# A change to a kernel

A Trainium2 kernel in raw Bass. Each change is traced through the code before it is run; then its result is given, and at the end why.

## The inputs

The reference program's inputs, by name, type and shape:

~~~text
L0_attn_x: float32 [16, 512, 256]
L0_attn_ln1_g: float32 [256]
L0_attn_ln1_b: float32 [256]
L0_attn_ln2_g: float32 [256]
L0_attn_ln2_b: float32 [256]
L0_attn_W_qkv: float32 [256, 768]
L0_attn_W_O: float32 [256, 256]
L0_attn_b_O: float32 [256]
L0_attn_W_ug: float32 [256, 384]
L0_attn_b_ug: float32 [384]
L0_attn_B_w: float32 [256, 128]
L0_attn_A: float32 [128]
L0_attn_C_w: float32 [128, 256]
L0_attn_mlp_W1: float32 [256, 1024]
L0_attn_mlp_b1: float32 [1024]
L0_attn_mlp_W2: float32 [1024, 256]
L0_attn_mlp_b2: float32 [256]
L0_ffn_gate_w: float32 [256, 8]
L0_ffn_dense_1_w: float32 [8, 1024, 256]
L0_ffn_dense_1_b: float32 [8, 1024]
L0_ffn_dense_2_w: float32 [8, 256, 512]
L0_ffn_dense_2_b: float32 [8, 256]
L0_c: float32 [16, 256]
L0_wmod: float32 [256, 1536]
~~~

## The kernel

This version passes the check below. Parts that the changes do not touch are left out, as marked.

~~~python
import math
from contextlib import ExitStack
import concourse.bass as bass
from concourse import mybir
ALU = mybir.AluOpType
ACT = mybir.ActivationFunctionType
AX = mybir.AxisListType
F32 = mybir.dt.float32
F16 = mybir.dt.float16
BF16 = mybir.dt.bfloat16
I32 = mybir.dt.int32
U32 = mybir.dt.uint32
P = 128
D = 256
KD = D // P
L = 512
TT = L // P
# ... lines 18 to 25 left out
E = 8
F = 512
FC = F // P
# ... lines 29 to 35 stand in the diff
BLANK = 3 * ROWS
class Counter:
    def __init__(self, sem, per):
        self.sem, self.per = sem, per
    def at(self, i, n):
        return max(i * self.per + n, 0) if isinstance(i, int) else i * self.per + n
# ... lines 42 to 44 left out
    def sb(self, name, shape, dt=F32):
        return self.ctx.enter_context(self.nc.sbuf_tensor(self.phase + name, shape, dt))
    def ps(self, name, shape, dt=F32):
        return self.ctx.enter_context(self.nc.psum_tensor(self.phase + name, shape, dt))
    def counter(self, name, per=1):
        return Counter(self.ctx.enter_context(self.nc.semaphore(self.phase + name)), per)
def wait_alone(eng, sem, value, passed):
    eng.wait_ge(sem, value).then_inc(passed.sem, 1)
def seed_inverse_root(dve, sig, i, n, var, v, y):
    dve.tensor_scalar(v, var, EPS, None, ALU.add).then_inc(sig.sem, 1)
    dve.wait_ge(sig.sem, sig.at(i, n + 1))
    dve.tensor_scalar(y.bitcast(I32), v.bitcast(I32), 1, None, ALU.logical_shift_right).then_inc(sig.sem, 1)
    dve.wait_ge(sig.sem, sig.at(i, n + 2))
    dve.tensor_scalar(y.bitcast(I32), y.bitcast(I32), -1.0, float(0x5F3759DF), ALU.mult, ALU.add
                      ).then_inc(sig.sem, 1)
def refine_inverse_root(pool, sig, i, n, v, y, a, passed):
    for _ in range(3):
        for op in (lambda: pool.tensor_tensor(a, y, y, ALU.mult),
                   lambda: pool.tensor_tensor(a, a, v, ALU.mult),
                   lambda: pool.tensor_scalar(a, a, -0.5, 1.5, ALU.mult, ALU.add),
                   lambda: pool.tensor_tensor(y, y, a, ALU.mult)):
            op().then_inc(sig.sem, 1)
            n += 1
            wait_alone(pool, sig.sem, sig.at(i, n), passed)
def inverse_root(dve, sig, i, var, v, y, a):
    n = 0
    steps = [lambda: dve.tensor_scalar(v, var, EPS, None, ALU.add),
             lambda: dve.tensor_scalar(y.bitcast(I32), v.bitcast(I32), 1, None, ALU.logical_shift_right),
             lambda: dve.tensor_scalar(y.bitcast(I32), y.bitcast(I32), -1.0, float(0x5F3759DF), ALU.mult, ALU.add),
             lambda: dve.tensor_scalar(v, v, -0.5, None, ALU.mult)]
    for _ in range(3):
        steps += [lambda: dve.tensor_tensor(a, y, y, ALU.mult),
                  lambda: dve.tensor_tensor(a, a, v, ALU.mult),
                  lambda: dve.scalar_tensor_tensor(out=y, in0=a, scalar=1.5, in1=y, op0=ALU.add, op1=ALU.mult)]
    for step in steps:
        step().then_inc(sig.sem, 1)
        n += 1
        dve.wait_ge(sig.sem, sig.at(i, n))
# ... lines 83 to 86 left out
class Startup:
    def __init__(self, nc, ctx, din, w, scratch, out, n_rows, banks):
        self.din, self.w, self.scratch, self.out, self.n_rows, self.pm = din, w, scratch, out, n_rows, banks
        self.NB = din["cT"].shape[2]
# ... lines 91 to 100 left out
        self.cT = m.sb("cT", [P, KD, self.NB])
        self.th = m.sb("th", [P, KD, self.NB])
        self.sc = m.sb("sc", [P, KD, self.NB])
        self.mod = m.sb("mod", [self.NB, 6 * D])
# ... lines 105 to 110 left out
        self.parts = m.sb("parts", [1, 3, 3, D], BF16)
# ... lines 112 to 126 stand in the diff
        self.made = m.counter("made")
# ... lines 128 to 136 left out
    def load_modulation(self, act):
        act.dma_start(self.cT[:], self.din["cT"]).then_inc(self.c_in.sem, 16)
        src = self.din["wmod"].rearrange("(k p) n -> p k n", p=P)
# ... lines 140 to 142 left out
    def load_job(self, sp, j):
        _, src, plus = self.jobs[j]
# ... lines 145 to 147 left out
    def load_vectors(self, sp):
        w, din = self.w, self.din
        for dst, src in ((w["g1"], din["ln1_g"]), (w["b1"], din["ln1_b"]), (w["bu"], din["b_u"]), (w["A"], din["A"]),
                         (w["g2"], din["ln2_g"]), (w["b2"], din["ln2_b"]), (w["mb1"], din["mlp_b1"])):
# ... lines 152 to 156 left out
        sp.dma_start(self.scratch["mod"][:, 0:2 * D], self.mod[:, 0:2 * D]).then_inc(self.mod_out.sem, 16)
    def store_rest(self, sp):
        sp.wait_ge(self.mod_sb.sem, 13)
        sp.dma_start(self.scratch["mod"][:, 2 * D:], self.mod[:, 2 * D:]).then_inc(self.mod_out.sem, 16)
# ... lines 161 to 169 left out
    def store_blanks(self, sp):
        sp.wait_ge(self.blanked.sem, 3)
        queue, out, xs = self.scratch["queue"], self.out, self.scratch["xs"]
        sp.dma_start(queue.rearrange("(p n) d -> p n d", n=BLANK), self.blank[0:queue.shape[0] // BLANK, :, :]
                     ).then_inc(self.blank_out.sem, 16)
        for dst, width in ((xs, 2 * D), (out, D)):
            sp.dma_start(dst[self.n_rows:self.n_rows + ROWS, :].rearrange("(r p) d -> p r d", p=P),
# ... lines 177 to 183 stand in the diff
            act.wait_ge(self.summed.sem, 1)
# ... lines 185 to 187 left out
    def low_part(self, eng, j, done):
        dst = self.jobs[j][0]
# ... lines 190 to 196 stand in the diff
                last = pe.matmul(self.pm[n][0:self.NB, :], self.sc[:, k, :], self.wmod[:, k, n * 512:(n + 1) * 512],
# ... lines 198 to 208 stand in the diff
    def raise_scale(self, dve, half, done):
        scale_ = self.mod[:, (3 * half + 1) * D:(3 * half + 2) * D]
        dve.wait_ge(self.mod_sb.sem, done)
        dve.tensor_scalar(scale_, scale_, 1.0, None, ALU.add).then_inc(self.mod_sb.sem, 1)
    def floor_gate(self, dve, half, done):
        gate_ = self.mod[:, (3 * half + 2) * D:(3 * half + 3) * D]
        dve.wait_ge(self.mod_sb.sem, done)
        dve.tensor_scalar(self.sgn[:], gate_, 0.0, 2.0, ALU.is_ge, ALU.mult).then_inc(self.mod_sb.sem, 1)
        dve.tensor_scalar(self.neg[:], gate_, -1.0, None, ALU.mult).then_inc(self.mod_sb.sem, 1)
        dve.wait_ge(self.mod_sb.sem, done + 2)
# ... lines 219 to 230 left out
    def add_drive(self, dve):
        src = self.stage[2]
# ... lines 233 to 251 left out
    def constants(self, pool):
        n = 0
        def step(ins):
            nonlocal n
            n += 1
            ins.then_inc(self.filled.sem, 1)
            pool.wait_ge(self.filled.sem, n)
        step(pool.memset(self.w["identf"][:], 1.0))
        step(pool.affine_select(out=self.w["identf"][:], in_=self.w["identf"][:], compare_op=ALU.is_equal, fill=0.0,
                                base=0, pattern=[[-1, P]], channel_multiplier=1))
# ... lines 262 to 288 left out
        step(pool.affine_select(out=self.w["pick"][:], in_=self.w["pick"][:], compare_op=ALU.is_equal, fill=0.0,
                                base=0, pattern=[[-1, 4], [0, P]], channel_multiplier=1))
        step(pool.memset(self.w["before"][:], 1.0))
        step(pool.affine_select(out=self.w["before"][:], in_=self.w["before"][:], compare_op=ALU.is_gt, fill=0.0,
                                base=0, pattern=[[1, P]], channel_multiplier=-1))
# ... lines 294 to 302 left out
        pool.sem_inc(self.made.sem, 1)
    def blanks(self, pool):
        pool.memset(self.zeros[:], 0.0).then_inc(self.blanked.sem, 1)
        pool.memset(self.blank[:], 0.0).then_inc(self.blanked.sem, 1)
# ... lines 307 to 325 stand in the diff
        xTh, xTl, V, mx = (w[n] for n in ("xTh", "xTl", "V", "mx"))
        Kt = m.sb("Kt", [P, 2, 2, L], F16)
        Kz = w["Kz"]
        drv = m.sb("drv", [P, L])
        st = m.sb("st", [P, L])
        sth = m.sb("sth", [P, L], F16)
        stl = m.sb("stl", [P, L], F16)
        prob = m.sb("prob", [P, 2, PAIRS * P])
        rden = m.sb("rden", [P, 2, KD, WIN])
        on = m.sb("on", [P, 2, KD, WIN])
# ... lines 336 to 342 stand in the diff
        pm = m.ps("pm", [P, 512])
        maxT = pm[:, 0:P // 2].bitcast(BF16)
        x_bank = k_bank = [sc[:, 0, :], sc[:, 1, :]]
        q_bank = [pj[:, 0, :], pj[:, 1, :]]
        drive_bank = sc[:, 2, :]
        v_bank = [sc[:, 3, :], pj[:, 0, :], pj[:, 1, :], pv[:]]
        gate_bank = [pj[:, 0, :], pj[:, 1, :]]
# ... lines 350 to 359 stand in the diff
        h_kept = m.counter("h_kept", 16)
        xT_mm = m.counter("xT_mm", 2)
# ... lines 362 to 391 left out
        gate_sb = m.counter("gate_sb", 2)
# ... lines 393 to 402 stand in the diff
        steps = range(NW + 3)
# ... lines 404 to 412 left out
        def _(sp):
# ... lines 414 to 416 left out
            def load_tile(b, t):
                sp.dma_start(x[:, t, :], din["x"][bass.ds(b, 1), t * P:(t + 1) * P, :].rearrange(
                    "a p d -> (a p) d")).then_inc(x_in.sem, 16)
# ... lines 420 to 425 stand in the diff
            def body(b, more):
                sp.wait_ge(k_lo.sem, k_lo.at(b, 2))
                for j in range(4):
                    r = slice(32 * j, 32 * j + 32)
# ... lines 430 to 432 left out
                sp.wait_ge(x1_sb.sem, x1_sb.at(b, 0))
# ... lines 434 to 440 left out
                for n, (part, t) in enumerate((("gate", 0), ("gate", 1), ("x", 0), ("gate", 2), ("x", 1), ("gate", 3),
# ... lines 442 to 446 left out
                    if part == "gate":
                        sp.dma_start(scratch["xs"][bass.ds(b * L + t * P, P), D:2 * D], gate
# ... lines 449 to 454 stand in the diff
                sp.dma_start(scratch["x1"][bass.ds(b, 1), :, :].rearrange("a (t p) d -> p (a t) d", p=P),
                             x1[:]).then_inc(x1_out.sem, 16)
# ... lines 457 to 468 left out
            body(0, True)
# ... lines 470 to 477 stand in the diff
        @block.tensor
        def _(pe):
            def transpose_x(b):
                pe.wait_ge(s_norm1.sem, s_norm1.at(b, 4))
                pe.wait_ge(maxed.sem, maxed.at(b, 0))
                for k in range(KD):
# ... lines 484 to 486 left out
                    last.then_inc(xT_mm.sem, 1)
# ... lines 488 to 655 left out
        def _(act):
            def affine(b):
                for k in range(KD):
                    act.wait_ge(xT_mm.sem, xT_mm.at(b, k + 1))
                    if k == 0:
                        act.wait_ge(xT_lo.sem, xT_lo.at(b, 0))
                    act.activation(xTf[:, k, :], x_bank[k], ACT.Identity, bias=w["b1"][:, k:k + 1],
                                   scale=w["g1"][:, k:k + 1]).then_inc(xT_f.sem, 1)
# ... lines 664 to 669 stand in the diff
                    act.copy(Kt[:, 0, c, :], k_bank[c]).then_inc(k_hi.sem, 1)
            def open_gates(b, u):
                act.wait_ge(gate_mm.sem, gate_mm.at(b, u + 1))
                if u == 0:
                    act.wait_ge(x1_sb.sem, x1_sb.at(b, 0))
                act.activation(mix[:, 2 * u:2 * u + 2, :].rearrange("p t d -> p (t d)"), gate_bank[u],
                               ACT.Tanh, scale=0.5).then_inc(gate_sb.sem, 1)
            def body(b, last):
# ... lines 678 to 691 left out
                for s in steps:
                    if 0 <= s - 1 < NW:
                        n = s - 1
                        act.wait_ge(k_scores.sem, k_scores.at(b, n + 1))
                        act.activation(prob[:, n % 2, :].rearrange("p (c j) -> p c j", c=2), sc[:, 2:4, :],
                                       ACT.Exp, scale=SCALE).then_inc(exped.sem, 1)
# ... lines 698 to 702 left out
                    if 0 <= s - 3 < NW:
# ... lines 704 to 709 stand in the diff
# ... lines 710 to 720 left out
# ... lines 721 to 735 stand in the diff
        def layer_norms(dve, b, part):
# ... lines 737 to 741 left out
            if part == 2:
                dve.wait_ge(xT_mm.sem, xT_mm.at(b, 0))
# ... lines 744 to 754 left out
        def _(dve):
# ... lines 756 to 760 left out
            def mix_tokens(b, t):
# ... lines 762 to 764 left out
                dve.scalar_tensor_tensor(out=mix[:, t, :], in0=mix[:, t, :], scalar=1.0, in1=out_bank[t][:, 0:D],
                                         op0=ALU.add, op1=ALU.mult).then_inc(gated.sem, 1)
# ... lines 767 to 770 left out
            def low_keys(b):
                for c in range(2):
                    dve.wait_ge(k_hi.sem, k_hi.at(b, c + 1))
# ... lines 774 to 779 stand in the diff
                for c in range(2):
                    dve.wait_ge(q_hi.sem, q_hi.at(b, 2 * c + 2))
                    for par in range(2):
                        dve.scalar_tensor_tensor(out=Ql[:, c, :, par, :], in0=by_window(q_bank[c]),
                                                 scalar=w["parity"][:, par:par + 1], in1=Qh[:, c, :, par, :],
                                                 op0=ALU.mult, op1=ALU.subtract).then_inc(q_lo.sem, 1)
                if not last:
                    layer_norms(dve, b + 1, 2)
                for s in steps:
# ... lines 789 to 799 left out
                    if 0 <= s - 3 < NW:
# ... lines 801 to 804 left out
                        if n > 1:
# ... lines 806 to 814 stand in the diff
                    if s == 0:
                        dve.wait_ge(drive_sb.sem, drive_sb.at(b, 1))
                        dve.wait_ge(st_lo.sem, st_lo.at(b, 0))
                        dve.tensor_tensor_scan(st[:], w["A"][:, 0:1].to_broadcast([P, L]), drv[:], 0.0, ALU.mult,
                                               ALU.add).then_inc(scanned.sem, 1)
# ... lines 820 to 825 left out
# ... lines 826 to 840 stand in the diff
                                      ALU.mult).then_inc(done.sem, 1)
# ... lines 842 to 845 left out
            dve.wait_ge(s_seed.sem, SEED)
# ... lines 847 to 854 left out
            for n, (i, op) in enumerate(((1, ALU.mult), (0, ALU.add))):
                src = nrm if i == 1 else h
# ... lines 857 to 861 left out
            dve.wait_ge(s_seed.sem, 2 * SEED)
# ... lines 863 to 871 left out
# ... lines 872 to 879 stand in the diff
                pool.tensor_tensor(h[:], nrm[:], shsc[:, 1:2, :].to_broadcast([P, TT, D]), ALU.mult
                                   ).then_inc(s_h.sem, 1)
                pool.wait_ge(s_h.sem, s_h.at(b, 1))
                pool.tensor_tensor(h[:], h[:], shsc[:, 0:1, :].to_broadcast([P, TT, D]), ALU.add
                                   ).then_inc(s_h.sem, 1)
            def body(b, last):
                if not last:
                    inverse_deviation(b + 1, 0)
# ... lines 888 to 905 stand in the diff
            start.constants(pool)
# ... lines 907 to 915 stand in the diff
HB = 4
POOLED = (0, 1, 2, 3)
def mlp(nc, din, w, x_w, scratch, out, NB, keep, capacity):
# ... lines 919 to 933 stand in the diff
        hd = [m.sb(n, [P, FMC, L], F16) for n in ("hidh", "hidl")]
        stage = m.sb("stage", [P, PIECE])
        piece = expert_pieces(din, x_w, stage)
        x2 = m.sb("x2", [P, TT, D])
        h2 = m.sb("h2", [P, TT, D])
# ... lines 939 to 957 left out
# ... lines 958 to 970 stand in the diff
# ... lines 971 to 980 left out
        s_h2 = m.counter("s_h2", TT)
# ... lines 982 to 1004 left out
        def half(ap, t):
            return ap[:, t % 2, 0:D]
        def rows_of(ap, b):
            return ap[bass.ds(b, 1), :, :].rearrange("a (t p) d -> p (a t) d", p=P)
        def token_rows(ap, b, lo, hi):
# ... lines 1010 to 1021 stand in the diff
                sp.wait_ge(x2_sb.sem, x2_sb.at(b, 0))
                sp.dma_start(xb[:], rows_of(scratch["x1"], b)).then_inc(xb_in.sem, 16)
                sp.dma_start(x[:], rows_of(din["x"], b)).then_inc(xb_in.sem, 16)
                sp.dma_start(ga[:], scratch["mod"][bass.ds(b, 1), 2 * D:3 * D].rearrange("a (i d) -> a i d", i=1)
                             .to_broadcast([P, 1, D])).then_inc(xb_in.sem, 16)
# ... lines 1027 to 1040 stand in the diff
                                            w["identf"][:])
                    last.then_inc(xT_mm.sem, 1)
# ... lines 1043 to 1111 left out
        def _(act):
# ... lines 1113 to 1117 left out
            def x_parts(b):
                for k in range(KD):
                    act.wait_ge(xT_mm.sem, xT_mm.at(b, k + 1))
                    act.activation(xTf[:, k, :], pj[:, k, :], ACT.Identity, bias=w["b2"][:, k:k + 1],
                                   scale=w["g2"][:, k:k + 1]).then_inc(xT_f.sem, 1)
# ... lines 1123 to 1168 left out
            act.wait_ge(x2_out.sem, 16 * NB)
# ... lines 1170 to 1214 stand in the diff
                dve.wait_ge(row_out.sem, row_out.at(a, 0))
                dve.wait_ge(hT_mm.sem, hT_mm.at(a, 0))
                dve.tensor_copy(rows[:, :, 0, :], h2[:]).then_inc(row_hi.sem, 1)
                dve.wait_ge(row_hi.sem, row_hi.at(a, 1))
                dve.tensor_tensor(rows[:, :, 1, :], h2[:], rows[:, :, 0, :], ALU.subtract).then_inc(row_lo.sem, 1)
            def choose(a):
                n = 0
                def step(ins, wait=True):
                    nonlocal n
                    ins.then_inc(route.sem, 1)
                    n += 1
                    if wait:
                        wait_alone(dve, route.sem, route.at(a, n), dve_passed)
# ... lines 1228 to 1240 left out
            def place(a):
# ... lines 1242 to 1261 left out
                for k, sign in ((0, 0.5), (1, -0.5)):
                    dve.tensor_scalar(entry[:, :, k, 1], gap[:], sign, 0.5, ALU.mult, ALU.add).then_inc(route.sem, 1)
                dve.wait_ge(counted.sem, counted.at(a, 1))
                dve.tensor_scalar(ids[:], ids[:], float(L), None, ALU.add).then_inc(counted.sem, 1)
# ... lines 1266 to 1271 left out
            def add_x1(b, t):
                if t == 0:
                    dve.wait_ge(xb_in.sem, xb_in.at(b, 48))
# ... lines 1275 to 1290 stand in the diff
                        dve.tensor_tensor(hd[1][:, c, :], hid[:, c % HB, :], hd[0][:, c, :], ALU.subtract
                                          ).then_inc(hid_lo.sem, 1)
                if behind >= 1:
# ... lines 1294 to 1303 left out
                if behind >= 2:
                    choose(b - 2)
                add_x1(b, 3)
                for n, (_, area, places) in enumerate(piece(b)):
# ... lines 1308 to 1321 stand in the diff
            for a in (NB - 2, NB - 1):
# ... lines 1323 to 1325 left out
        def _(pool):
            def send(a):
                wait_alone(pool, counted.sem, counted.at(a, 1), pool_passed)
                wait_alone(pool, route.sem, route.at(a, 20), pool_passed)
# ... lines 1330 to 1362 left out
def plan(nc, keep, capacity, n_tiles):
    with ExitStack() as ctx:
# ... lines 1365 to 1368 left out
        tile, ex, before, first = (row(n, n_tiles) for n in ("tile", "ex", "before", "first"))
# ... lines 1370 to 1404 left out
                lambda: dve.tensor_copy(keep["tiles"][:, 0, :], ex[:]),
                lambda: dve.tensor_copy(keep["tiles"][:, 1, :], first[:]),
# ... lines 1407 to 1410 left out
    half = FC // 2
# ... lines 1412 to 1451 left out
def experts(nc, w, x, keep, scratch, out, capacity, n_tiles):
# ... lines 1453 to 1458 left out
    with ExitStack() as ctx:
# ... lines 1460 to 1472 left out
        py = m.ps("py", [P, 2, 512])
# ... lines 1474 to 1483 left out
        passed = m.counter("passed")
# ... lines 1485 to 1499 left out
            return eng.value_load(keep["tiles"][0:1, 0, bass.ds(tile, 1)], min_val=0, max_val=E - 1)
        def row_of(eng, tile):
            return eng.value_load(keep["tiles"][0:1, 1, bass.ds(tile, 1)], min_val=0, max_val=last_row)
# ... lines 1503 to 1596 left out
        def _(dve):
            def body(tile, i, s):
# ... lines 1599 to 1608 left out
                def low(q):
# ... lines 1610 to 1670 left out
def program(nc, din, out, scratch, NB):
    capacity = NB * L + ROWS
    with ExitStack() as ctx:
        m = Memory(nc, ctx, "w_")
        w = {}
        keep = {"base": m.sb("base", [P, E]), "tiles": m.sb("tiles", [1, 2, n_tiles(NB)], I32)}
        def const(name, shape, dt=F32):
# ... lines 1678 to 1683 left out
        with ExitStack() as dense:
# ... lines 1685 to 1687 left out
            const("before", [P, P], BF16)
# ... lines 1689 to 1694 stand in the diff
                m = Memory(nc, mixer_only, "w_")
# ... lines 1696 to 1710 left out
                for name in ("xTh", "xTl"):
                    const(name, [P, KD, WIN + L], F16)
# ... lines 1713 to 1719 stand in the diff
                 "b1": m.sb("b1", [P, E, 2 * FC]), "b2": m.sb("b2", [P, E, D])}
            mlp(nc, din, w, x, scratch, out, NB, keep, capacity)
            plan(nc, keep, capacity, n_tiles(NB))
            expert_weights(nc, din, x, NB)
# ... lines 1724 to 1728 left out
    NB = a["x"].shape[0]
# ... lines 1730 to 1746 left out
def build(nc, arrays):
    NB = arrays["x"].shape[0]
    capacity = NB * L + ROWS
    din = {n: nc.dram_tensor(f"in_{n}", v.shape, mybir.dt.from_np(v.dtype), kind="ExternalInput").ap()
           for n, v in arrays.items()}
    out = nc.dram_tensor("out", (NB * L + ROWS, D), F32, kind="ExternalOutput").ap()
# ... lines 1753 to 1759 stand in the diff
# ... lines 1760 to 1764 left out
    NB = arrays["x"].shape[0]
# ... lines 1766 to 1768 left out
~~~

## The check

Each version is built for the chip and then run in the instruction-level simulator with its race detector on. The run must end, and the outputs must be finite and agree with the reference within bounds. A version can fail by a data race, a semaphore race, a deadlock, NaN or inf, wrong values, a read of memory that it has not written, or a refusal by the build. The simulator fills memory that was never written with NaN and refuses most reads of bytes that still belong to an earlier tile.

## Change 1, to the kernel above

~~~diff
--- before.py
+++ after.py
@@ -29,7 +29,7 @@
 EPS = 1e-5
 MASKED = -1e30
 SCALE = DH ** -0.5
-SEED, NEWTON = 3, 12
+SEED, NEWTON, SHIFT = 3, 12, 2
 ROOT = 13
 PIECE = 2 * F + FC // 2 * D
 ROWS = 256
@@ -112,15 +112,13 @@
         self.c_in = m.counter("c_in")
         self.b_in = m.counter("b_in")
         self.v_in = m.counter("v_in")
-        self.tanh_c = m.counter("tanh_c")
-        self.silu_c = m.counter("silu_c")
+        self.c_made = m.counter("c_made")
         self.mod_mm = m.counter("mod_mm")
         self.mod_sb = m.counter("mod_sb")
         self.mod_out = m.counter("mod_out")
         self.summed = m.counter("summed")
         self.high = m.counter("high")
         self.low = m.counter("low")
-        self.low_late = m.counter("low_late")
         self.grouped = m.counter("grouped")
         self.shaped = m.counter("shaped")
         self.filled = m.counter("filled")
@@ -177,7 +175,7 @@
                          self.zeros[:, :, 0:width]).then_inc(self.blank_out.sem, 16)
     def tanh(self, act):
         act.wait_ge(self.c_in.sem, 16)
-        act.activation(self.th[:], self.cT[:], ACT.Tanh, scale=0.5).then_inc(self.tanh_c.sem, 1)
+        act.activation(self.th[:], self.cT[:], ACT.Tanh, scale=0.5).then_inc(self.c_made.sem, 1)
     def high_part(self, act, j):
         dst, _, plus = self.jobs[j]
         if plus is not None:
@@ -190,7 +188,7 @@
         eng.wait_ge(self.high.sem, j + 1)
         eng.tensor_tensor(dst[1][:], self.stage[j][:], dst[0][:], ALU.subtract).then_inc(done.sem, 1)
     def modulation(self, pe):
-        pe.wait_ge(self.silu_c.sem, 2)
+        pe.wait_ge(self.c_made.sem, 3)
         for n in range(3):
             pe.wait_ge(self.mod_in[n].sem, 16)
             for k in range(KD):
@@ -198,11 +196,11 @@
                                  start=(k == 0), stop=(k == KD - 1))
             last.then_inc(self.mod_mm.sem, 1)
     def silu(self, dve):
-        dve.wait_ge(self.tanh_c.sem, 1)
+        dve.wait_ge(self.c_made.sem, 1)
         dve.scalar_tensor_tensor(out=self.sc[:], in0=self.th[:], scalar=1.0, in1=self.cT[:], op0=ALU.add,
-                                 op1=ALU.mult).then_inc(self.silu_c.sem, 1)
-        dve.wait_ge(self.silu_c.sem, 1)
-        dve.tensor_scalar(self.sc[:], self.sc[:], 0.5, None, ALU.mult).then_inc(self.silu_c.sem, 1)
+                                 op1=ALU.mult).then_inc(self.c_made.sem, 1)
+        dve.wait_ge(self.c_made.sem, 2)
+        dve.tensor_scalar(self.sc[:], self.sc[:], 0.5, None, ALU.mult).then_inc(self.c_made.sem, 1)
     def copy_modulation(self, dve, n):
         dve.wait_ge(self.mod_mm.sem, n + 1)
         dve.tensor_copy(self.mod[:, n * 512:(n + 1) * 512], self.pm[n][0:self.NB, :]).then_inc(self.mod_sb.sem, 1)
@@ -307,19 +305,20 @@
         pool.wait_ge(self.blanked.sem, 2)
         pool.iota(self.blank[:, :, 0:1].bitcast(I32), pattern=[[0, BLANK // ROWS], [1, ROWS]], base=self.n_rows,
                   channel_multiplier=0).then_inc(self.blanked.sem, 1)
-def mixer(nc, din, w, scratch, out, NB):
+def mixer(nc, din, w, keep, scratch, out, NB):
     with ExitStack() as ctx:
         m = Memory(nc, ctx, "mixer_")
         x = m.sb("x", [P, TT, D])
         shsc = m.sb("shsc", [P, 2, D])
-        nrm = m.sb("nrm", [P, TT, D])
+        nrm, x1 = keep["nrm"], keep["x1"]
         h = m.sb("h", [P, TT, D])
         hres = m.sb("hres", [P, TT, D])
-        stats = m.sb("stats", [P, TT, 6])
-        mv = m.sb("mv", [P, TT, 2])
-        ve = m.sb("ve", [P, TT])
-        rs = m.sb("rs", [P, TT])
-        nt = m.sb("nt", [P, TT])
+        stats = m.sb("stats", [P, 2 * TT, 6])
+        mv = m.sb("mv", [P, 2 * TT, 2])
+        ve = m.sb("ve", [P, 2 * TT])
+        rs = m.sb("rs", [P, 2 * TT])
+        nt = m.sb("nt", [P, 2 * TT])
+        off = m.sb("off", [P, TT])
         xTf = m.sb("xTf", [P, KD, L])
         Qh = m.sb("Qh", [P, 2, NW, 2, WIN], F16)
         Ql = m.sb("Ql", [P, 2, NW, 2, WIN], F16)
@@ -336,7 +335,6 @@
         oTh = m.sb("oTh", [P, 2, L], F16)
         oTl = m.sb("oTl", [P, 2, L], F16)
         mix = m.sb("mix", [P, TT, D])
-        x1 = m.sb("x1", [P, TT, D])
         sc = m.ps("sc", [P, 4, 512])
         pj = m.ps("pj", [P, 2, 512])
         pv = m.ps("pv", [P, 512])
@@ -350,10 +348,12 @@
         out_bank = [pm[:], sc[:, 2, :], sc[:, 3, :], pv[:]]
         x_in = m.counter("x_in", 16 * TT + 16)
         dve_passed, pool_passed = m.counter("dve_passed"), m.counter("pool_passed")
-        s_stats = m.counter("s_stats", 8)
-        s_aggr = m.counter("s_aggr", 8)
+        s_moments = m.counter("s_moments", 16)
+        x1_moments = m.counter("x1_moments", 8)
+        n1_sb = m.counter("n1_sb", TT)
+        n1_out, x1_out, n1_in = keep["n1_out"], keep["x1_out"], keep["n1_in"]
         s_seed = m.counter("s_seed", 2 * SEED)
-        s_rstd = m.counter("s_rstd", 2 * NEWTON)
+        s_rstd = m.counter("s_rstd", 2 * NEWTON + SHIFT)
         s_norm0 = m.counter("s_norm0", 4)
         s_h = m.counter("s_h", 2)
         s_norm1 = m.counter("s_norm1", 4)
@@ -393,10 +393,8 @@
         gated = m.counter("gated", TT)
         mixed = m.counter("mixed", TT)
         x1_sb = m.counter("x1_sb", TT)
-        x1_out = m.counter("x1_out", 16)
         gate_out = m.counter("gate_out", 16 * TT)
         h_first = m.counter("h_first")
-        root_first = m.counter("root_first")
         start = Startup(nc, ctx, din, w, scratch, out, NB * L, [pm[:], pv[:], sc[:, 3, :]])
         block = ctx.enter_context(nc.Block(no_gpsimd_drain=True))
         pvT = [bank[:, 0:2 * KD * WIN].rearrange("p (v g q) -> p v g q", v=2, g=KD) for bank in (pv, pj[:, 1, :])]
@@ -420,6 +418,9 @@
             def load_x(b):
                 for t in range(TT):
                     load_tile(b, t)
+            def store_n1(b, t):
+                sp.dma_start(scratch["n1"][bass.ds(b, 1), t * P:(t + 2) * P, :].rearrange("a (t p) d -> p (a t) d", p=P),
+                             x1[:, t:t + 2, :]).then_inc(n1_out.sem, 16)
             def load_modulation(b):
                 row = scratch["mod"][bass.ds(b, 1), 0:2 * D].rearrange("a (i d) -> a i d", i=2)
                 sp.dma_start(shsc[:], row.to_broadcast([P, 2, D])).then_inc(x_in.sem, 16)
@@ -449,6 +450,9 @@
                                      ).then_inc(gate_out.sem, 16)
                     elif more:
                         load_tile(b + 2, t)
+                    if n > 5 and not (isinstance(b, int) and b == 0):
+                        sp.wait_ge(n1_sb.sem, n1_sb.at(b - 1, 2 * n - 10))
+                        store_n1(b - 1, 2 * n - 12)
                 if more:
                     load_modulation(b + 2)
                 sp.wait_ge(x1_sb.sem, x1_sb.at(b, TT))
@@ -470,8 +474,10 @@
             with sp.Fori(1, NB - 2) as b:
                 body(b, True)
             body(NB - 2, False)
+            sp.wait_ge(xT_mm.sem, 2 * NB)
+            sp.wait_ge(n1_out.sem, n1_out.at(NB - 2, 0))
+            sp.dma_start(nrm[:], scratch["n1"][0, :, :].rearrange("(t p) d -> p t d", p=P)).then_inc(n1_in.sem, 16)
             body(NB - 1, False)
-            sp.wait_ge(x1_out.sem, 16 * NB)
             sp.wait_ge(start.blank_out.sem, 48)
             sp.wait_ge(start.v_in.sem, 16 * 7)
             sp.wait_ge(gate_out.sem, 16 * TT * NB)
@@ -664,6 +670,13 @@
                 for k in range(KD):
                     act.wait_ge(xT_f.sem, xT_f.at(b, k + 1))
                     act.copy(xTh[:, k, WIN:], xTf[:, k, :]).then_inc(xT_hi.sem, 1)
+            def normalize_x1(b, tiles):
+                done = (NB, NEWTON) if isinstance(b, int) and b == NB - 2 else (b + 2, 2 * NEWTON)
+                act.wait_ge(s_rstd.sem, s_rstd.at(done[0], done[1] + SHIFT))
+                act.wait_ge(x1_out.sem, x1_out.at(b + 1, 0))
+                for t in tiles:
+                    act.activation(x1[:, t, :], x1[:, t, :], ACT.Identity, bias=off[:, t:t + 1],
+                                   scale=rs[:, TT + t:TT + t + 1]).then_inc(n1_sb.sem, 1)
             def high_keys(b):
                 for c in range(2):
                     act.wait_ge(k_mm.sem, k_mm.at(b, c + 1))
@@ -704,6 +717,8 @@
                         n = s - 3
                         act.wait_ge(o_norm.sem, o_norm.at(b, n + 1))
                         act.copy(oTh[:, :, WIN * n:WIN * n + WIN], on[:, n % 2, :, :]).then_inc(oT_hi.sem, 1)
+                    if s in (6, 7) and not (isinstance(b, int) and b == 0):
+                        normalize_x1(b - 1, (2 * s - 12, 2 * s - 11))
                     if s == NW + 1 and not last:
                         affine(b + 1)
                 if not last:
@@ -721,15 +736,30 @@
             loop(act, body)
         def moments(dve, b, src, tiles):
             for t in tiles:
-                dve.bn_stats(stats[:, t, :], src[:, t, :]).then_inc(s_stats.sem, 1)
+                dve.bn_stats(stats[:, t, :], src[:, t, :]).then_inc(s_moments.sem, 1)
+        def columns_of(b, half):
+            return slice(TT if isinstance(b, int) and b == NB else 0,
+                         2 * TT if half == 1 and not (isinstance(b, int) and b < 2) else TT)
         def aggregate(dve, b, half):
-            wait_alone(dve, s_stats.sem, s_stats.at(b, 4 * half + 4), dve_passed)
+            if not (isinstance(b, int) and b == NB):
+                wait_alone(dve, s_moments.sem, s_moments.at(b, 8 * half + 4), dve_passed)
+                for t in range(TT):
+                    dve.bn_aggr(mv[:, t, :], stats[:, t, :]).then_inc(s_moments.sem, 1)
+                dve.wait_ge(s_moments.sem, s_moments.at(b, 8 * half + 8))
+            cols = columns_of(b, half)
+            if cols.stop > TT:
+                dve.wait_ge(x1_moments.sem, x1_moments.at(b - 1, 0))
+            seed_inverse_root(dve, s_seed, b, 0 if isinstance(b, int) and b == NB else SEED * half, mv[:, cols, 1], ve[:, cols], rs[:, cols])
+        def x1_stats(dve, b):
+            dve.wait_ge(x1_sb.sem, x1_sb.at(b + 1, 0))
             for t in range(TT):
-                dve.bn_aggr(mv[:, t, :], stats[:, t, :]).then_inc(s_aggr.sem, 1)
-            dve.wait_ge(s_aggr.sem, s_aggr.at(b, 4 * half + 4))
-            seed_inverse_root(dve, s_seed, b, SEED * half, mv[:, :, 1], ve[:], rs[:])
+                dve.bn_stats(stats[:, TT + t, :], x1[:, t, :]).then_inc(x1_moments.sem, 1)
+        def x1_mean(dve, b):
+            wait_alone(dve, x1_moments.sem, x1_moments.at(b, 4), dve_passed)
+            for t in range(TT):
+                dve.bn_aggr(mv[:, TT + t, :], stats[:, TT + t, :]).then_inc(x1_moments.sem, 1)
         def normalize(dve, b, src, half, done):
-            dve.wait_ge(s_rstd.sem, s_rstd.at(b, NEWTON * (half + 1)))
+            dve.wait_ge(s_rstd.sem, s_rstd.at(b, NEWTON + half * (NEWTON + SHIFT)))
             for t in range(TT):
                 dve.tensor_scalar(nrm[:, t, :], src[:, t, :], mv[:, t, 0:1], rs[:, t:t + 1], ALU.subtract,
                                   ALU.mult).then_inc(done.sem, 1)
@@ -774,6 +804,7 @@
                     dve.tensor_tensor(Kt[:, 1, c, :], k_bank[c], Kt[:, 0, c, :], ALU.subtract
                                       ).then_inc(k_lo.sem, 1)
             def body(b, last):
+                first = isinstance(b, int) and b == 0
                 if not last:
                     layer_norms(dve, b + 1, 0)
                     layer_norms(dve, b + 1, 1)
@@ -806,9 +837,16 @@
                             dve.wait_ge(oT_lo.sem, oT_lo.at(b, n - 1))
                         dve.tensor_tensor(on[:, n % 2, :, :], pvT[n % 2][:, 0, :, :], rden[:, n % 2, :, :],
                                           ALU.mult).then_inc(o_norm.sem, 1)
+                    if not first:
+                        if s == 1:
+                            x1_stats(dve, b - 1)
+                        if s == 2:
+                            x1_mean(dve, b - 1)
                     if not last:
                         for part in NORMS.get(s, ()):
                             layer_norms(dve, b + 1, part)
+                    elif s == 3:
+                        aggregate(dve, NB, 1)
                     if s < NW:
                         dve.wait_ge(maxT_mm.sem, maxT_mm.at(b, s + 1))
                         dve.tensor_copy(w["shift"][:, s % 2, :], maxT).then_inc(maxT_sb.sem, 1)
@@ -826,15 +864,16 @@
                 if not last:
                     low_keys(b + 1)
             def refine(half):
-                n = 10 * half
+                n = NEWTON * half
                 for step in [lambda: dve.tensor_scalar(ve[:], ve[:], -0.5, None, ALU.mult)] + 3 * [
                         lambda: dve.tensor_tensor(nt[:], rs[:], rs[:], ALU.mult),
                         lambda: dve.tensor_tensor(nt[:], nt[:], ve[:], ALU.mult),
                         lambda: dve.scalar_tensor_tensor(out=rs[:], in0=nt[:], scalar=1.5, in1=rs[:], op0=ALU.add,
                                                          op1=ALU.mult)]:
-                    step().then_inc(root_first.sem, 1)
+                    step().then_inc(s_rstd.sem, 1)
                     n += 1
-                    dve.wait_ge(root_first.sem, n)
+                    dve.wait_ge(s_rstd.sem, n)
+                dve.sem_inc(s_rstd.sem, NEWTON + (SHIFT if half else 0) - 10)
             def normalize_first(src, done):
                 for t in range(TT):
                     dve.tensor_scalar(nrm[:, t, :], src[:, t, :], mv[:, t, 0:1], rs[:, t:t + 1], ALU.subtract,
@@ -872,8 +911,17 @@
         @block.gpsimd
         def _(pool):
             def inverse_deviation(b, half):
-                pool.wait_ge(s_seed.sem, s_seed.at(b, SEED * (half + 1)))
-                refine_inverse_root(pool, s_rstd, b, NEWTON * half, ve[:], rs[:], nt[:], pool_passed)
+                done = 0 if isinstance(b, int) and b == NB else half
+                pool.wait_ge(s_seed.sem, s_seed.at(b, SEED * (done + 1)))
+                cols = columns_of(b, half)
+                refine_inverse_root(pool, s_rstd, b, NEWTON * done, ve[:, cols], rs[:, cols], nt[:, cols], pool_passed)
+                if cols.stop > TT:
+                    n = NEWTON * (done + 1)
+                    pool.tensor_tensor(off[:], mv[:, TT:, 0], rs[:, TT:], ALU.mult).then_inc(s_rstd.sem, 1)
+                    wait_alone(pool, s_rstd.sem, s_rstd.at(b, n + 1), pool_passed)
+                    pool.tensor_scalar(off[:], off[:], -1.0, None, ALU.mult).then_inc(s_rstd.sem, 1)
+                elif half == 1:
+                    pool.sem_inc(s_rstd.sem, SHIFT)
             def modulate(b):
                 pool.wait_ge(s_norm0.sem, s_norm0.at(b, 4))
                 pool.wait_ge(h_kept.sem, h_kept.at(b, 0))
@@ -888,18 +936,17 @@
                     modulate(b + 1)
                 pool.wait_ge(st_hi.sem, st_hi.at(b, 1))
                 pool.tensor_tensor(stl[:], st[:], sth[:], ALU.subtract).then_inc(st_lo.sem, 1)
-                if not last:
-                    inverse_deviation(b + 1, 1)
-                else:
+                inverse_deviation(NB if last else b + 1, 1)
+                if last:
                     for j in range(6, 9):
-                        start.low_part(pool, j, start.low_late)
+                        start.low_part(pool, j, start.low)
                 for n in range(NW):
                     tok = slice(WIN * n, WIN * n + WIN)
                     pool.wait_ge(oT_hi.sem, oT_hi.at(b, n + 1))
                     pool.tensor_tensor(oTl[:, :, tok], on[:, n % 2, :, :], oTh[:, :, tok], ALU.subtract
                                        ).then_inc(oT_lo.sem, 1)
                 pool.wait_ge(h_kept.sem, h_kept.at(b, 16))
-                pool.wait_ge(x1_out.sem, x1_out.at(b, 0))
+                pool.wait_ge(n1_out.sem, n1_out.at(b, 0))
                 for t in range(TT):
                     pool.wait_ge(mixed.sem, mixed.at(b, t + 1))
                     pool.tensor_tensor(x1[:, t, :], mix[:, t, :], hres[:, t, :], ALU.add).then_inc(x1_sb.sem, 1)
@@ -907,9 +954,8 @@
             start.split_rows(pool)
             start.blanks(pool)
             pool.wait_ge(h_first.sem, 8)
-            pool.wait_ge(root_first.sem, 20)
+            pool.wait_ge(s_rstd.sem, 2 * NEWTON + SHIFT)
             pool.sem_inc(s_h.sem, 2)
-            pool.sem_inc(s_rstd.sem, 2 * NEWTON)
             loop(pool, body)
 ROUTE = 20
 GATE_TOP = 9.0 / (1.0 + math.exp(-1.702 * 9.0))
@@ -919,15 +965,14 @@
     assert NB <= 2 * E
     with ExitStack() as ctx:
         m = Memory(nc, ctx, "mlp_")
-        xa = m.sb("xa", [P, TT, D])
         xb = m.sb("xb", [P, TT, D])
         x = m.sb("x", [P, TT, D])
         ga = m.sb("ga", [P, 1, D])
         shsc = m.sb("shsc", [P, 2, D])
-        nrm = m.sb("nrm", [P, TT, D])
-        stats = m.sb("stats", [P, 2, TT, 6])
-        mv = m.sb("mv", [P, 2, TT, 2])
-        ve, rs, nt = (m.sb(n, [P, 2, TT]) for n in ("ve", "rs", "nt"))
+        nrm, x1 = keep["nrm"], keep["x1"]
+        stats = m.sb("stats", [P, TT, 6])
+        mv = m.sb("mv", [P, TT, 2])
+        ve, rs, nt = (m.sb(n, [P, TT]) for n in ("ve", "rs", "nt"))
         xTf = m.sb("xTf", [P, KD, L])
         xT = [m.sb(n, [P, KD, L], F16) for n in ("xTh", "xTl")]
         hid = m.sb("hid", [P, HB, L])
@@ -958,13 +1003,12 @@
         pg = m.ps("pg", [P, 512])
         pp = m.ps("pp", [P, 512])
         base = keep["base"]
-        xa_in = m.counter("xa_in", 16)
+        n1_in, n1_out, x1_out = keep["n1_in"], keep["n1_out"], keep["x1_out"]
         xb_in = m.counter("xb_in", 48)
         sh_in = m.counter("sh_in", 16)
         dve_passed, pool_passed = m.counter("dve_passed"), m.counter("pool_passed")
-        s_stats, s_aggr = m.counter("s_stats", 4), m.counter("s_aggr", 4)
         root = m.counter("root", ROOT)
-        s_norm = m.counter("s_norm", 4)
+        last_norm = m.counter("last_norm")
         t_stats, t_aggr = m.counter("t_stats", 4), m.counter("t_aggr", 4)
         t_norm = m.counter("t_norm", 4)
         xT_mm, xT_f = m.counter("xT_mm", 2), m.counter("xT_f", 2)
@@ -1010,12 +1054,16 @@
             return ap[bass.ds(b * L, L), lo:hi].rearrange("(t p) d -> p t d", p=P)
         @block.sync
         def _(sp):
-            def load_x1(b):
-                sp.dma_start(xa[:], rows_of(scratch["x1"], b)).then_inc(xa_in.sem, 16)
             def body(b, behind, last):
+                if behind == 1:
+                    sp.wait_ge(last_norm.sem, TT)
+                    for t in (0, 2):
+                        sp.dma_start(rows_of(scratch["n1"], NB - 1)[:, t:t + 2, :], x1[:, t:t + 2, :]
+                                     ).then_inc(n1_out.sem, 16)
+                    sp.wait_ge(n1_out.sem, n1_out.at(NB, 0))
                 if not last:
-                    sp.wait_ge(s_norm.sem, s_norm.at(b + 1, 0))
-                    load_x1(b + 1)
+                    sp.wait_ge(xT_mm.sem, xT_mm.at(b, 2))
+                    sp.dma_start(nrm[:], rows_of(scratch["n1"], b + 1)).then_inc(n1_in.sem, 16)
                 sp.wait_ge(piece_lo.sem, piece_lo.at(b, 0))
                 for src, area, _ in piece(b):
                     sp.dma_start(area, src).then_inc(piece_in.sem, 16)
@@ -1027,14 +1075,14 @@
                 sp.wait_ge(s_h2.sem, s_h2.at(b, 0))
                 sp.dma_start(shsc[:], scratch["mod"][bass.ds(b, 1), 3 * D:5 * D]
                              .rearrange("a (i d) -> a i d", i=2).to_broadcast([P, 2, D])).then_inc(sh_in.sem, 16)
-            load_x1(0)
+            sp.wait_ge(x1_out.sem, 16 * NB)
             loop(sp, body)
         @block.tensor
         def _(pe):
             def transpose_x(b):
                 for k in range(KD):
                     if k == 0:
-                        pe.wait_ge(s_norm.sem, s_norm.at(b, 4))
+                        pe.wait_ge(n1_in.sem, n1_in.at(b + 1, 0))
                         pe.wait_ge(hid_f.sem, hid_f.at(b, 0))
                     for t in range(TT):
                         last = pe.transpose(pj[:, k, t * P:(t + 1) * P], nrm[:, t, k * P:(k + 1) * P],
@@ -1170,45 +1218,34 @@
             act.wait_ge(row_out.sem, 16 * NB)
         @block.vector
         def _(dve):
-            def moments_x1(b):
-                dve.wait_ge(xa_in.sem, xa_in.at(b, 16))
+            def last_x1():
+                dve.wait_ge(x1_out.sem, 16 * NB)
                 for t in range(TT):
-                    dve.bn_stats(stats[:, 0, t, :], xa[:, t, :]).then_inc(s_stats.sem, 1)
+                    dve.bn_stats(stats[:, t, :], x1[:, t, :]).then_inc(t_stats.sem, 1)
+                deviations(0)
+                for t in range(TT):
+                    dve.tensor_scalar(x1[:, t, :], x1[:, t, :], mv[:, t, 0:1], rs[:, t:t + 1], ALU.subtract,
+                                      ALU.mult).then_inc(last_norm.sem, 1)
             def moments_x2(a):
                 for t in range(TT):
                     dve.wait_ge(x2_sb.sem, x2_sb.at(a, t + 1))
-                    dve.bn_stats(stats[:, 1, t, :], x2[:, t, :]).then_inc(t_stats.sem, 1)
-            def deviations(passed, of_x1, of_x2):
-                if of_x1 is not None:
-                    dve.wait_ge(s_norm.sem, s_norm.at(of_x1, 0))
-                    wait_alone(dve, s_stats.sem, s_stats.at(of_x1, 4), dve_passed)
-                    for t in range(TT):
-                        dve.bn_aggr(mv[:, 0, t, :], stats[:, 0, t, :]).then_inc(s_aggr.sem, 1)
-                if of_x2 is not None:
-                    dve.wait_ge(s_h2.sem, s_h2.at(of_x2, 0))
-                    wait_alone(dve, t_stats.sem, t_stats.at(of_x2, 4), dve_passed)
-                    for t in range(TT):
-                        dve.bn_aggr(mv[:, 1, t, :], stats[:, 1, t, :]).then_inc(t_aggr.sem, 1)
-                    dve.wait_ge(t_aggr.sem, t_aggr.at(of_x2, 4))
-                if of_x1 is not None:
-                    dve.wait_ge(s_aggr.sem, s_aggr.at(of_x1, 4))
-                k = slice(0 if of_x1 is not None else 1, 2 if of_x2 is not None else 1)
-                inverse_root(dve, root, passed, mv[:, k, :, 1], ve[:, k, :], rs[:, k, :], nt[:, k, :])
-            def norm_x1(b):
-                dve.wait_ge(xT_mm.sem, xT_mm.at(b, 0))
+                    dve.bn_stats(stats[:, t, :], x2[:, t, :]).then_inc(t_stats.sem, 1)
+            def deviations(passed):
+                wait_alone(dve, t_stats.sem, t_stats.at(passed, 4), dve_passed)
                 for t in range(TT):
-                    dve.tensor_scalar(nrm[:, t, :], xa[:, t, :], mv[:, 0, t, 0:1], rs[:, 0, t:t + 1], ALU.subtract,
-                                      ALU.mult).then_inc(s_norm.sem, 1)
+                    dve.bn_aggr(mv[:, t, :], stats[:, t, :]).then_inc(t_aggr.sem, 1)
+                dve.wait_ge(t_aggr.sem, t_aggr.at(passed, 4))
+                inverse_root(dve, root, passed, mv[:, :, 1], ve[:], rs[:], nt[:])
             def scale_x2(a):
                 dve.wait_ge(sh_in.sem, sh_in.at(a, 16))
                 dve.wait_ge(row_lo.sem, row_lo.at(a, 0))
                 for t in range(TT):
-                    dve.scalar_tensor_tensor(out=h2[:, t, :], in0=x2[:, t, :], scalar=mv[:, 1, t, 0:1],
+                    dve.scalar_tensor_tensor(out=h2[:, t, :], in0=x2[:, t, :], scalar=mv[:, t, 0:1],
                                              in1=shsc[:, 1, :], op0=ALU.subtract, op1=ALU.mult).then_inc(t_norm.sem, 1)
             def shift_x2(a):
                 for t in range(TT):
                     dve.wait_ge(t_norm.sem, t_norm.at(a, t + 1))
-                    dve.scalar_tensor_tensor(out=h2[:, t, :], in0=h2[:, t, :], scalar=rs[:, 1, t:t + 1],
+                    dve.scalar_tensor_tensor(out=h2[:, t, :], in0=h2[:, t, :], scalar=rs[:, t:t + 1],
                                              in1=shsc[:, 0, :], op0=ALU.mult, op1=ALU.add).then_inc(s_h2.sem, 1)
             def split_rows(a):
                 dve.wait_ge(s_h2.sem, s_h2.at(a, TT))
@@ -1275,16 +1312,14 @@
                 dve.wait_ge(out_mm.sem, out_mm.at(b, t + 1))
                 dve.tensor_tensor(xb[:, t, :], half(po, t), xb[:, t, :], ALU.add).then_inc(out_sb.sem, 1)
             def body(b, behind, last):
-                if not last:
-                    moments_x1(b + 1)
+                if behind == 0:
+                    last_x1()
                 if behind >= 3:
                     place(b - 3)
                 if behind >= 1:
                     moments_x2(b - 1)
-                if behind >= 1 or not last:
-                    deviations(b + 1, None if last else b + 1, b - 1 if behind >= 1 else None)
-                if not last:
-                    norm_x1(b + 1)
+                    dve.wait_ge(s_h2.sem, s_h2.at(b - 1, 0))
+                    deviations(b)
                 for c in range(FMC):
                     if c not in POOLED:
                         dve.wait_ge(hid_hi.sem, hid_hi.at(b, c + 1))
@@ -1308,14 +1343,12 @@
                     dve.wait_ge(piece_hi.sem, piece_hi.at(b, n + 1))
                     dve.tensor_tensor(places[1], area, places[0], ALU.subtract).then_inc(piece_lo.sem, 1)
             dve.wait_ge(ready.sem, 3)
-            moments_x1(0)
-            deviations(0, 0, None)
-            norm_x1(0)
             low_x(0)
             loop(dve, body)
             place(NB - 3)
             moments_x2(NB - 1)
-            deviations(NB + 1, None, NB - 1)
+            dve.wait_ge(s_h2.sem, s_h2.at(NB - 1, 0))
+            deviations(NB)
             scale_x2(NB - 1)
             shift_x2(NB - 1)
             split_rows(NB - 1)
@@ -1689,6 +1722,9 @@
             const("b23", [P, D], BF16)
             for name, k in (("g1", KD), ("b1", KD), ("g2", KD), ("b2", KD), ("mb1", FMC), ("bu", 1), ("A", 1)):
                 const(name, [P, k])
+            for name in ("nrm", "x1"):
+                keep[name] = m.sb(name, [P, TT, D])
+            keep.update(n1_in=m.counter("n1_in", 16), n1_out=m.counter("n1_out", 32), x1_out=m.counter("x1_out", 16))
             halves("w1", KD, FM)
             halves("w2", FMC, D)
             with ExitStack() as mixer_only:
@@ -1713,7 +1749,7 @@
                 const("Kz", [P, 2, 2, 2, WIN + L], F16)
                 const("V", [P, NW, PAIRS, 2, 2 * DH])
                 const("halfone", [P, 2, 2 * DH])
-                mixer(nc, din, w, scratch, out, NB)
+                mixer(nc, din, w, keep, scratch, out, NB)
             m = Memory(nc, dense, "x_")
             x = {"w1": [m.sb(f"w1{i}", [P, 2 * E, 2 * F], F16) for i in range(2)],
                  "w2": [m.sb(f"w2{i}", [P, 2 * E, FC // 2, D], F16) for i in range(2)],
@@ -1753,7 +1789,7 @@
     queue_rows = E * capacity + ROWS
     queue_rows += -queue_rows % BLANK
     scratch = {}
-    for name, shape, dt in (("mod", (NB, 6 * D), F32), ("x1", (NB, L, D), F32),
+    for name, shape, dt in (("mod", (NB, 6 * D), F32), ("x1", (NB, L, D), F32), ("n1", (NB, L, D), F32),
                             ("xs", (NB * L + ROWS, 2 * D), F32), ("queue", (queue_rows, 2), F32)):
         scratch[name] = nc.dram_tensor(f"scratch_{name}", shape, dt).ap()
     program(nc, din, out, scratch, NB)
~~~

### Trace

1. Hunks in order.
- `SHIFT = 2` is added.
- Startup: `tanh_c` and `silu_c` merge into `c_made`; `low_late` is removed.
- Mixer memory: `nrm` and `x1` move to `keep`; `stats`, `mv`, `ve`, `rs`, `nt` widen to 2·TT columns; `off` is new.
- Counters: `s_moments` (16), `x1_moments` (8), `n1_sb` (4), `s_rstd` (26 per trip); `root_first` goes.
- SP: `store_n1` in the store loop, a load of `nrm` from `scratch["n1"][0]`; the final `x1_out` wait goes.
- ACT: `normalize_x1` rewrites `x1` in place at s = 6, 7.
- DVE: `columns_of`, `aggregate`, `x1_stats`, `x1_mean`, `normalize`, `refine`.
- Pool: `inverse_deviation` writes `off`; `low_part` counts on `start.low`; the `x1` writer waits on `n1_out`.
- MLP: `xa`, `s_norm`, `s_stats`, `s_aggr` go; `last_x1`; `nrm` arrives by DMA.
- `program`/`build`: kept tiles and counters, `scratch["n1"]`.

2. `c_made`. ACT adds 1 after the tanh. DVE waits 1, adds (2), waits 2, adds (3). PE waits 3. Each increment follows a wait on the one before, so the chain is ordered.

3. `start.low` merged. Pool jobs 6 to 8 now increment the semaphore of the early jobs. The lines that wait on `low` are left out.

4. `s_moments` and `s_rstd`. Per trip, half 0 gives 4 stats (4) and 4 aggregates (8), half 1 gives 12 and 16. The waits `8*half+4` and `8*half+8` match.
`refine(0)` counts 1 to 10, waits 10, then adds 12 + 0 − 10 = 2, reaching 12. `refine(1)` starts at n = 12, ends at 22 and adds 4, reaching 26 = `2*NEWTON+SHIFT`, which Pool waits for.
In body b, Pool adds 12 for half 0, and 12 plus 2 for half 1 (two `off` operations, or `sem_inc` when b+1 < 2). `normalize` waits 12 and 26 of the trip. In the last body `done = 0`: 12 + 2 gives 26·NB + 14, equal to `s_rstd.at(NB, NEWTON + SHIFT)` in `normalize_x1(NB-2)`. `s_seed` in that body reaches 6·NB + 3, which Pool waits for. The counts agree, provided ACT's `loop` passes the last trip as an int; `loop` is left out.

5. Startup `refine` on the widened tiles. Question: does it read bytes nobody wrote? The steps in `refine` keep their operands unchanged: `dve.tensor_scalar(ve[:], ve[:], -0.5, None, ALU.mult)`, `dve.tensor_tensor(nt[:], rs[:], rs[:], ALU.mult)`, and so on. `ve`, `rs`, `nt` now have shape [128, 8].
The startup code runs before the loop for b = 0: `dve.wait_ge(s_seed.sem, SEED)` and `dve.wait_ge(s_seed.sem, 2 * SEED)` stand there, and Pool waits for 26 on `s_rstd` before its loop, a value only `refine(0)` and `refine(1)` can supply. The only printed writer that seeds `ve` and `rs` is `seed_inverse_root` in `aggregate`, with `ve[:, cols]`, `rs[:, cols]`.
`columns_of(0, 0)`: start 0, stop TT, since half is 0. `columns_of(0, 1)`: b is an int below 2, so stop is TT again. Both seeds write columns 0 to 3 only.
Columns 4 to 7 of `ve` and `rs` are first written by `aggregate(dve, 2, 1)` in body 1, long after startup. A wider seed at startup is not possible through `aggregate` with b = 0 or 1, and would read `mv[:, 4:8, 1]`, which `x1_mean` first writes in body 1.
No printed line clears `ve` or `rs`; the tiles are allocated in `mixer` and not handed to `Startup`, and the old shape needed no clearing. So the first step of `refine(0)` reads `ve[:, 4:8]`, 16 bytes per partition never written under that name, and the second reads `rs[:, 4:8]`. This happens on every schedule, in DVE program order, before trip 0.
What follows: the simulator either refuses the read or supplies NaN. The mixer is the first phase, so these bytes belong to no earlier tile on the printed lines. The NaN is written back into columns 4 to 7 of `ve`, `nt`, `rs`. `normalize_first` uses `rs[:, t:t+1]` for t < 4 only. `aggregate(dve, 2, 1)` overwrites `ve` and `rs` columns 4 to 7, and Pool's first Newton step overwrites `nt`. The NaN therefore never reaches an output, but the read of unwritten memory is itself a listed failure.

6. `x1` chain in body b ≥ 1. `x1_stats(b-1)` waits `x1_sb` ≥ 4b, which Pool reaches at the end of body b−1. `x1_mean` gives 8b on `x1_moments`; `aggregate(b+1, 1)` waits `x1_moments.at(b, 0)` = 8b. If `NORMS` placed that aggregate before s = 2, DVE would wait on itself; `NORMS` is left out, and `elif s == 3` points to step 3.
ACT's in-place write waits for `s_rstd`, which follows the seed, which follows the stats reads, and for `x1_out` ≥ 16b, the end of the raw `x1` store. Both readers are closed off.

7. `n1` stores. The loop prints six entries and presumably has eight; n = 6 waits `n1_sb` 4(b−1)+2 and stores tiles 0, 1; n = 7 waits +4 and stores tiles 2, 3. Pool's rewrite of `x1` waits `n1_out` ≥ 32b, both stores complete. For b = 0 that is 0, and for b = 1 it is 32, supplied in SP body 1 before its `x1_sb` wait. The earlier waits of that SP loop are left out, so a cycle through them cannot be tested.

8. Reuse of `off`, `rs[:, 4:]`, `mv[:, 4:]`. ACT reads `off` and `rs` in body b; DVE's next seed follows `x1_stats(b)`, which waits on Pool's `x1` writes, which wait on `n1_out`, which follows `n1_sb`. The chain orders them, and Pool's read of `mv[:, 4:, 0]` precedes its own `x1_sb` increments after a waited `s_rstd`.

9. `nrm` load at the end of the mixer. It waits `xT_mm` ≥ 2·NB, the last transposes, and `n1_out.at(NB-2, 0)`. After body NB−2 the SP has issued 32(NB−2), so this is the full count. Row 0 is landed before it is read.

10. MLP. `last_x1` waits `x1_out` ≥ 16·NB, takes pass 0 of `t_stats`, `t_aggr`, `root`; `moments_x2(b-1)` with `deviations(b)` takes pass b; the tail takes pass NB. SP body 1 waits `last_norm` 4, stores row NB−1, waits 32·NB. PE waits `n1_in` 16(b+1): one load from the mixer plus one per body, each behind `xT_mm.at(b, 2)`. In body 1, `deviations(1)` rewrites `mv` and `rs` that `last_x1` read with only `s_h2.at(0, 0)` = 0 as a new wait; waits on DVE-dependent work lie between, and whether they cover `last_norm` depends on lines left out. A possible race, met late.

11. Space. `nrm` and `x1` move rather than grow in the mixer; in the MLP `xa` and `nrm` go while the kept pair stays. Growth in these two phases is near zero.

12. Weighing. The read of `ve[:, 4:8]` and `rs[:, 4:8]` in `refine(0)` is certain and comes before the first trip. The `start.low` merge and the MLP reuse are only possible, and later. The values read are discarded before use, so the version passes if the check lets such a read through, and fails as NaN if the simulator flags non-finite results on the way. The forecast is failure by a read of unwritten memory in startup `refine`.

Verdict before the run: it reads memory that it has not written, or goes out of bounds (chance of passing: 22 in 100).

### Result

The version read memory that it had not written, or went out of bounds.

~~~text
RuntimeError: Attempt to read data for sbuf tensor mixer_ve (id: 62) accessed memory that's partially uninitialized
~~~

## Trying a fix

Step 5 found this fault: `mixer_ve` in the message is the `ve` widened to 2*TT = 8 columns, which `refine` reads whole although the startup seeds fill columns 0 to 3. A repair must limit `ve`, `rs` and `nt` in `refine` to 0:TT; clearing the rest would refine meaningless columns.

~~~diff
--- before.py
+++ after.py
@@ -866,8 +866,9 @@
             def refine(half):
                 n = NEWTON * half
-                for step in [lambda: dve.tensor_scalar(ve[:], ve[:], -0.5, None, ALU.mult)] + 3 * [
-                        lambda: dve.tensor_tensor(nt[:], rs[:], rs[:], ALU.mult),
-                        lambda: dve.tensor_tensor(nt[:], nt[:], ve[:], ALU.mult),
-                        lambda: dve.scalar_tensor_tensor(out=rs[:], in0=nt[:], scalar=1.5, in1=rs[:], op0=ALU.add,
+                v, y, a = ve[:, 0:TT], rs[:, 0:TT], nt[:, 0:TT]
+                for step in [lambda: dve.tensor_scalar(v, v, -0.5, None, ALU.mult)] + 3 * [
+                        lambda: dve.tensor_tensor(a, y, y, ALU.mult),
+                        lambda: dve.tensor_tensor(a, a, v, ALU.mult),
+                        lambda: dve.scalar_tensor_tensor(out=y, in0=a, scalar=1.5, in1=y, op0=ALU.add,
                                                          op1=ALU.mult)]:
                     step().then_inc(s_rstd.sem, 1)
~~~

Every operand of `refine` now lies in columns 0 to 3, which both startup seeds write; the ten increments and the totals 12 and 26 stay as they were, and no space is added. The remaining risk is a fault hidden behind this one: the merged `start.low` count, the order of the `n1` stores, or the reuse of `mv` and `rs` in the MLP after `last_x1` without a wait on `last_norm`. These make a pass likely but far from certain. Chance of passing: 66 in 100.

The patched version passed the check.

The run confirms that the startup read was the only fault the check found; the patched version was not run on a chip. The patch cures it: `refine` now touches only `[:, 0:TT]`, with no wait or order added and nothing of the change given up. The cause's "the startup seeds fill columns 0 to 3" rests partly on left-out calls in the startup code. No other printed place needs the same mending. The sentence "A repair must limit `ve`, `rs` and `nt`" is too strict: writing columns 4 to 7 of `ve` and `rs` before `refine` would also remove the read of unwritten bytes. The seeds write columns 0 to 3 of `ve` and `rs` only; those of `nt` are written by the first multiply in `refine` before they are read.

## Why change 1 failed

The deciding rule comes from the stated check: every byte that a VectorE `tensor_scalar` or `tensor_tensor` reads must have been written before, even where its value is later discarded.

Before the change the same whole-tile operands were safe, because `ve` was `[P, TT]` and the seed wrote `ve[:]` and `rs[:]` whole.

By the code only the checker objects: the steps are elementwise, and the later seed and Pool's first Newton step overwrite the extra columns before use (not run on a chip).

The trace in hindsight. Step 5 decided it; it inferred the startup seed calls from left-out lines, and the message agrees with the inference. Step 10 leaves out that `deviations(1)` also waits for `t_stats` to reach 8 before rewriting `mv`. Step 12's doubt is settled: the simulator refuses the read. Steps 3, 4, 6, 7 and 10 rested in part on left-out lines (`low` waits, `loop`, `NORMS`, the waits of the SP loop and of the MLP). The patched version keeps the `start.low` merge and the MLP reuse of `mv` and `rs` unchanged, and the simulator reported neither; that settles nothing about the chip.

To carry over. When a tile is widened and its writer is narrowed to a computed slice, check every unchanged `tile[:]` read, startup code included, against the columns written at that point.
